# A change to a kernel

A Trainium2 kernel in raw Bass. Each change is traced through the code before it is run; then its result is given, and at the end why.

## The inputs

From the reference program:

~~~python
kernel_name = 'mk_dlrm_tower_d1_rec_r8_9a555a'
~~~

The reference program's inputs, by name, type and shape:

~~~text
r_dense_x: float32 [512, 128]
ids: int32 [512, 26]
tbl_0: float32 [125000, 128]
tbl_1: float32 [1000, 128]
tbl_2: float32 [12500, 128]
tbl_3: float32 [12500, 128]
tbl_4: float32 [1250, 128]
tbl_5: float32 [1000, 128]
tbl_6: float32 [1250, 128]
tbl_7: float32 [12500, 128]
tbl_8: float32 [1000, 128]
tbl_9: float32 [1000, 128]
tbl_10: float32 [1000, 128]
tbl_11: float32 [1250, 128]
tbl_12: float32 [1000, 128]
tbl_13: float32 [1000, 128]
tbl_14: float32 [1000, 128]
tbl_15: float32 [12500, 128]
tbl_16: float32 [1000, 128]
tbl_17: float32 [12500, 128]
tbl_18: float32 [1250, 128]
tbl_19: float32 [1000, 128]
tbl_20: float32 [1250, 128]
tbl_21: float32 [12500, 128]
tbl_22: float32 [12500, 128]
tbl_23: float32 [1250, 128]
tbl_24: float32 [1250, 128]
tbl_25: float32 [1000, 128]
W_top1: float32 [479, 512]
b_top1: float32 [512]
W_top2: float32 [512, 256]
b_top2: float32 [256]
W_top3: float32 [256, 1]
~~~

## The kernel

This version passes the check below.

~~~python
from contextlib import ExitStack
import concourse.bass as bass
from concourse import mybir
P = 128
B = 512
D = 128
NTAB = 26
F = NTAB + 1
DENSE = NTAB
PAIRS = F * (F - 1) // 2
N1, N2 = 512, 256
TILES = B // P
S = 32
SLOTS = P // S
BANK = 512
HALF = S // 2
C1, C2 = N1 // P, N2 // P
LOOKUP = [1, 5, 8, 9, 10, 12, 13, 14, 16, 19, 25]
NL = len(LOOKUP)
VOC = 1000
VC = 8
VK = VOC // VC
VM = VK // 16 * 16
VD = 3
ACHUNKS = [2] * NL
ABEFORE = [sum(ACHUNKS[:_k]) for _k in range(NL + 1)]
AWAY = 2
RAW = 3
WARM = 12
ROWB = 3
GATHER = [f for f in range(NTAB) if f not in LOOKUP]
NGA = len(GATHER)
GROUPS = [GATHER[_n:_n + 4] for _n in range(0, NGA, 4)]
NG = len(GROUPS)
ORDER = GATHER + LOOKUP + [DENSE]
SLOT_OF = {f: n for n, f in enumerate(ORDER)}
GROUPS_AFTER = {1: [0], 2: [1], 3: [2], 4: [3], 5: [4], 6: [5], 7: [6], 8: [7], 10: [8]}
FI = F - 1
GSIZE = [3, 3, 3, 3, 3, 3, 4, 4]
GFROM = [sum(GSIZE[:_g]) for _g in range(len(GSIZE))]
GPITCH = [_a + _m for _a, _m in zip(GFROM, GSIZE)]
GAT = [sum(_m * _p for _m, _p in zip(GSIZE[:_g], GPITCH)) for _g in range(len(GSIZE) + 1)]
ZC = 3
ZK = GAT[-1] // ZC
assert ZK * ZC == GAT[-1] and ZK <= P and sum(GSIZE) == FI
AHALF = 5
JHALF = GFROM[AHALF]
def pair_rows():
    row = {(a, b): a * (2 * F - a - 1) // 2 + b - a - 1 for a in range(F) for b in range(a + 1, F)}
    out = [None] * (ZC * P)
    for g, size in enumerate(GSIZE):
        for m in range(size):
            j = GFROM[g] + m + 1
            for i in range(j):
                c, n = divmod(GAT[g] + m * GPITCH[g] + i, ZK)
                out[c * P + n] = row[tuple(sorted((ORDER[i], ORDER[j])))]
    return out
def build(nc, denseT_in, ids, ids_lookup, tables, W1, W2, small, y):
    fp32 = mybir.dt.float32
    fp32r = mybir.dt.float32r
    u32 = mybir.dt.uint32
    i32 = mybir.dt.int32
    i16 = mybir.dt.int16
    ALU = mybir.AluOpType
    ACT = mybir.ActivationFunctionType
    with ExitStack() as ctx:
        def sb(name, shape, dt=fp32):
            return ctx.enter_context(nc.sbuf_tensor(name, shape, dt))
        def ps(name, shape):
            return ctx.enter_context(nc.psum_tensor(name, shape, fp32))
        def sem(name):
            return ctx.enter_context(nc.semaphore(name))
        ids_sb = sb("ids_sb", [P, TILES, NTAB], i32)
        ids_bc = sb("ids_bc", [P, NL, B], i16)
        rows = sb("rows", [P, ROWB, NGA, D])
        ident = sb("ident", [P, P])
        ident_r = sb("ident_r", [P, P], fp32r)
        vnr_i = sb("vnr_i", [P, VC], i32)
        vnr = sb("vnr", [P, VC])
        table_raw = sb("table_raw", [VK, RAW, VC, D])
        table_hi = sb("table_hi", [VK, 2, VC, D], fp32r)
        table_lo = sb("table_lo", [VK, 2, VC, D], fp32r)
        onehot = sb("onehot", [VK, 2, VC, B], fp32r)
        away = sb("away", [VK, 2, AWAY, B])
        featT = sb("featT", [P, TILES, F, P])
        denseT = sb("denseT", [P, TILES, P])
        gramT = sb("gramT", [P, FI, S])
        z = sb("z", [P, 2, GAT[-1]])
        zT = sb("zT", [P, ZC, 2, P])
        w1 = sb("w1", [P, ZC + 1, N1])
        w2 = sb("w2", [P, C1, N2])
        consts = sb("consts", [P, C1 + C2 + C2])
        h1T = sb("h1T", [P, 2, C1, P])
        h2T = sb("h2T", [P, 2, C2, P])
        y_row = sb("y_row", [1, P, TILES])
        b1c, b2c, w3 = consts[:, 0:C1], consts[:, C1:C1 + C2], consts[:, C1 + C2:]
        ps_tp = [ps(f"ps_tp{i}", [P, 4, P]) for i in range(2)]
        ps_gram = ps("ps_gram", [P, 2, BANK])
        ps_z = ps("ps_z", [P, BANK // P, P])
        ps_h1 = [ps(f"ps_h1{i}", [P, TILES, P]) for i in range(2)]
        ps_h2_bank = ps("ps_h2", [P, BANK // P, P])
        vnr_ps = ps_h1[1][0:VK, 0, 0:VC]
        last_z = [ps_tp[0][:, 0, :], ps_z[:, 1, :], ps_gram[:, 0, 0:P]]
        ps_h2 = [ps_h2_bank] * (TILES - 1) + [ps_tp[1]]
        table_bank = [ps_gram[:, k % 2, :] for k in range(NL)]
        ids_in = sem("ids_in")
        bc_in = [sem(f"bc_in_{i}") for i in range(3)]
        dense_in = sem("dense_in")
        dense_used = sem("dense_used")
        w1_in = sem("w1_in")
        w2_in = sem("w2_in")
        small_in = sem("small_in")
        raw_in = [sem(f"raw_in_{i}") for i in range(RAW)]
        ident_zero = sem("ident_zero")
        ident_ready = sem("ident_ready")
        ident_r_ready = sem("ident_r_ready")
        vnr_ready = sem("vnr_ready")
        vnr_copied = sem("vnr_copied")
        rows_in = [[sem(f"rows_in_{t}_{g}") for g in range(len(GROUPS))] for t in range(TILES)]
        hi_done = sem("hi_done")
        lo_done = sem("lo_done")
        onehot_dve = sem("onehot_dve")
        away_done = sem("away_done")
        warm_done = sem("warm_done")
        onehot_act = sem("onehot_act")
        table_done = sem("table_done")
        table_used = sem("table_used")
        group_done = sem("group_done")
        group_used = sem("group_used")
        gram_done = sem("gram_done")
        gramT_done = sem("gramT_done")
        z_done = sem("z_done")
        z_act = sem("z_act")
        ztp_done = sem("ztp_done")
        zT_done = sem("zT_done")
        ztp_last = sem("ztp_last")
        zT_act = sem("zT_act")
        zT_dve = sem("zT_dve")
        h1_done = sem("h1_done")
        h1_relu = sem("h1_relu")
        h2_done = sem("h2_done")
        h2_relu = sem("h2_relu")
        y_done = sem("y_done")
        y_copied = sem("y_copied")
        y_out = sem("y_out")
        def square(g):
            return gramT[:, GFROM[g]:GFROM[g] + GSIZE[g], 0:GPITCH[g]]
        def packed(t, g):
            return z[:, t % 2, GAT[g]:GAT[g + 1]].rearrange("p (j i) -> p j i", i=GPITCH[g])
        def bc_ready(k):
            return bc_in[min(k, 2)], 16
        block = ctx.enter_context(nc.Block())
        @block.sync
        def _(sp):
            def load_table(k):
                src = tables[LOOKUP[k]].rearrange("(k c) d -> k c d", c=VC)
                if k >= RAW:
                    sp.wait_ge(hi_done, k - RAW + 1)
                    sp.wait_ge(lo_done, k - RAW + 1)
                sp.dma_start(table_raw[0:VM, k % RAW], src[0:VM]).then_inc(raw_in[k % RAW], 16)
                sp.dma_start(table_raw[VM:VK, k % RAW], src[VM:VK]).then_inc(raw_in[k % RAW], 16)
            def spread_ids(a, b, sem):
                sp.dma_start(ids_bc[:, a:b, :].rearrange("p k b -> p (k b)"),
                             ids_lookup[:, a * B:b * B].broadcast_to([P, (b - a) * B])).then_inc(sem, 16)
            def load_w1(c):
                sp.dma_start(w1[:, c, :], W1[:, c, :]).then_inc(w1_in, 16)
            def load_w2(c):
                sp.dma_start(w2[:, 2 * c:2 * c + 2, :], W2[:, 2 * c:2 * c + 2, :]).then_inc(w2_in, 16)
            sp.dma_start(ids_sb[:, :, :], ids.rearrange("(p t) f -> p t f", t=TILES)).then_inc(ids_in, 16)
            spread_ids(0, 1, bc_in[0])
            load_table(0)
            spread_ids(1, 2, bc_in[1])
            load_table(1)
            spread_ids(2, NL, bc_in[2])
            load_table(2)
            sp.dma_start(denseT[:, :, :], denseT_in.rearrange("d (t p) -> d t p", p=P)).then_inc(dense_in, 16)
            for c in range(ZC + 1):
                load_table(RAW + c)
                load_w1(c)
            for c in range(C1 // 2):
                load_table(RAW + ZC + 1 + c)
                load_w2(c)
            sp.dma_start(consts[:, :], small).then_inc(small_in, 16)
            for k in range(RAW + ZC + 1 + C1 // 2, NL):
                load_table(k)
            sp.wait_ge(y_copied, TILES)
            sp.dma_start(y.rearrange("(a b) o -> a (b o)", a=1), y_row[:, :, :].rearrange("a p t -> a (p t)")
                         ).then_inc(y_out, 16)
            sp.wait_ge(y_out, 16)
        @block.gpsimd
        def _(pool):
            nc.gpsimd.memset(ident[:, :], 0.0).then_inc(ident_zero, 1)
            nc.gpsimd.iota(vnr_i[:, :], pattern=[[1, VC]], base=0, channel_multiplier=VC).then_inc(vnr_ready, 1)
            pool.wait_ge(ident_zero, 1)
            nc.gpsimd.affine_select(out=ident[:, :], in_=ident[:, :], compare_op=ALU.not_equal, fill=1.0,
                                    base=0, pattern=[[-1, P]], channel_multiplier=1).then_inc(ident_ready, 1)
            pool.wait_ge(ids_in, 16)
            for t in range(TILES):
                if t >= ROWB:
                    pool.wait_ge(group_done, NG * (t - ROWB + 1))
                for n, f in enumerate(GATHER):
                    nc.gpsimd.indirect_dma_start(
                        out=rows[:, t % ROWB, n, :], out_offset=None, in_=tables[f],
                        in_offset=bass.IndirectOffsetOnAxis(ap=ids_sb[:, t, f:f + 1].bitcast(u32), axis=0),
                    ).then_inc(rows_in[t][n // 4], 16)
        @block.tensor
        def _(pe):
            def keep_busy(count, bank=ps_z):
                for _ in range(count):
                    nc.tensor.matmul(bank[:, 0:ZC, :], ident_r[:, :],
                                     ident_r[:, :].rearrange("k (o p) -> k o p", o=1).broadcast_to([P, ZC, P]),
                                     start=True, stop=True)
            def lookup(k):
                if k >= 2:
                    pe.wait_ge(table_used, k - 1)
                pe.wait_ge(hi_done, k + 1)
                for n in range(2 * VC):
                    part, c = (n // VC, n % VC) if k == 0 else (n % 2, n // 2)
                    if c in (0, VD) and part == 0:
                        pe.wait_ge(onehot_dve, 2 * k + c // VD + 1)
                    if c >= VC - ACHUNKS[k] and part == 0:
                        pe.wait_ge(onehot_act, ABEFORE[k + 1] - VC + c + 1)
                    if n == (VC if k == 0 else 1):
                        pe.wait_ge(lo_done, k + 1)
                    last = nc.tensor.matmul(table_bank[k][:, :], (table_hi, table_lo)[part][:, k % 2, c, :],
                                            onehot[:, k % 2, c, :], start=n == 0, stop=n == 2 * VC - 1)
                last.then_inc(table_done, 1)
            def transpose_group(n):
                t, g = n // NG, n % NG
                if n >= 2:
                    pe.wait_ge(group_used, n - 1)
                pe.wait_ge(rows_in[t][g], 16 * len(GROUPS[g]))
                for k in range(len(GROUPS[g])):
                    last = nc.tensor.transpose(ps_tp[n % 2][:, k, :], rows[:, t % ROWB, 4 * g + k, :], ident[:, :])
                last.then_inc(group_done, 1)
            def gram(t, bank):
                if bank == 0:
                    pe.wait_ge(group_used, NG * (t + 1))
                    pe.wait_ge(table_used, NL)
                    pe.wait_ge(dense_used, 1)
                    if t >= 1:
                        pe.wait_ge(gramT_done, t)
                for k in range(HALF):
                    for s in range(SLOTS):
                        p = s * S + bank * HALF + k
                        last = nc.tensor.matmul(ps_gram[s * S:s * S + FI, bank, k * FI:(k + 1) * FI], featT[:, t, 0:FI, p],
                                                featT[:, t, 1:F, p], start=True, stop=True, tile_position=(0, s * S))
                last.then_inc(gram_done, 1)
            def transpose_z(t):
                pe.wait_ge(z_done, t + 1)
                if t >= 1:
                    pe.wait_ge(zT_done, t)
                for c in range(ZC):
                    last = nc.tensor.transpose(ps_z[0:ZK, c, :], z[:, t % 2, c * ZK:(c + 1) * ZK], ident[:, :])
                last.then_inc(ztp_done, 1)
            def transpose_last_z(c):
                t = TILES - 1
                if c == 0:
                    pe.wait_ge(z_act, AHALF)
                else:
                    pe.wait_ge(z_done, t + c)
                if c == 1:
                    pe.wait_ge(zT_done, t)
                nc.tensor.transpose(last_z[c][0:ZK], z[:, t % 2, c * ZK:(c + 1) * ZK], ident[:, :]).then_inc(ztp_last, 1)
            def layer1_dense(t, half):
                if t == 0:
                    pe.wait_ge(w1_in, 16 * (ZC + 1))
                    pe.wait_ge(table_done, NL)
                else:
                    pe.wait_ge(h1_relu, C1 * (t - 1) + C1 // 2 * (half + 1))
                for n in range(C1 // 2):
                    m = slice((half * C1 // 2 + n) * P, (half * C1 // 2 + n + 1) * P)
                    nc.tensor.matmul(ps_h1[half][:, n, :], w1[:, ZC, m], denseT[:, t, :], start=n == 0, stop=False)
            def layer1_pairs(t, half, c):
                for n in range(C1 // 2):
                    m = slice((half * C1 // 2 + n) * P, (half * C1 // 2 + n + 1) * P)
                    last = nc.tensor.matmul(ps_h1[half][:, n, :], w1[0:ZK, c, m], zT[0:ZK, c, t % 2, :],
                                            start=False, stop=n == C1 // 2 - 1 and c == ZC - 1)
                if c == ZC - 1:
                    last.then_inc(h1_done, 1)
            def dense(t):
                layer1_dense(t, 0)
                layer1_dense(t, 1)
            def pairs(t):
                pe.wait_ge(zT_done, t + 1)
                for half in range(2):
                    for c in range(ZC):
                        layer1_pairs(t, half, c)
            def layer2(t, chunks=range(C1)):
                if t == 0:
                    pe.wait_ge(w2_in, 16 * C1 // 2)
                elif t < TILES - 1 and chunks[0] == 0:
                    pe.wait_ge(y_copied, t)
                for c in chunks:
                    pe.wait_ge(h1_relu, C1 * t + c + 1)
                    for n in range(C2):
                        last = nc.tensor.matmul(ps_h2[t][:, n, :], w2[:, c, n * P:(n + 1) * P], h1T[:, t % 2, c, :],
                                                start=c == 0 and n == 0, stop=c == C1 - 1 and n == C2 - 1)
                if chunks[-1] == C1 - 1:
                    last.then_inc(h2_done, 1)
            def layer3(t):
                pe.wait_ge(h2_relu, C2 * (t + 1))
                for c in range(C2):
                    last = nc.tensor.matmul(ps_h2[t][0:1, C2, :], w3[:, c:c + 1], h2T[:, t % 2, c, :],
                                            start=c == 0, stop=c == C2 - 1)
                last.then_inc(y_done, 1)
            pe.wait_ge(ident_r_ready, 1)
            keep_busy(WARM)
            pe.wait_ge(ident_ready, 1)
            for k in range(NL):
                lookup(k)
                for n in GROUPS_AFTER.get(k, []):
                    transpose_group(n)
            gram(0, 0)
            transpose_group(2 * NG + 1)
            gram(0, 1)
            dense(0)
            gram(1, 0)
            transpose_z(0)
            pairs(0)
            gram(1, 1)
            layer2(0)
            transpose_group(2 * NG + 2)
            transpose_z(1)
            dense(1)
            layer3(0)
            pairs(1)
            transpose_group(2 * NG + 3)
            layer2(1)
            gram(2, 0)
            layer3(1)
            transpose_group(3 * NG)
            gram(2, 1)
            dense(2)
            transpose_group(3 * NG + 1)
            transpose_z(2)
            pairs(2)
            layer2(2)
            transpose_group(3 * NG + 2)
            layer3(2)
            dense(3)
            pe.wait_ge(y_copied, TILES - 1)
            keep_busy(12, ps_h2_bank)
            transpose_group(3 * NG + 3)
            t = TILES - 1
            gram(t, 0)
            gram(t, 1)
            keep_busy(6, ps_h2_bank)
            for c in range(ZC):
                transpose_last_z(c)
                if c == 1:
                    pe.wait_ge(zT_act, 1)
                    layer1_pairs(t, 0, 0)
                    layer1_pairs(t, 1, 0)
            for c in range(1, ZC):
                pe.wait_ge(zT_dve, c)
                for half in range(2):
                    layer1_pairs(t, half, c)
            layer2(t)
            layer3(t)
        @block.scalar
        def _(act):
            def split_hi(k):
                act.wait_ge(raw_in[k % RAW], 32 * (k // RAW + 1))
                if k >= 2:
                    act.wait_ge(table_done, k - 1)
                nc.scalar.copy(table_hi[:, k % 2], table_raw[:, k % RAW]).then_inc(hi_done, 1)
            def write_away(k):
                act.wait_ge(*bc_ready(k))
                if k >= 2:
                    act.wait_ge(onehot_act, ABEFORE[k - 1])
                for a in range(ACHUNKS[k]):
                    c = VC - ACHUNKS[k] + a
                    nc.scalar.activation(away[:, k % 2, a, :], ids_bc[0:VK, k, :], ACT.Abs,
                                         scale=-1.0, bias=vnr[0:VK, c:c + 1]).then_inc(away_done, 1)
            def write_onehot(k):
                if k >= 2:
                    act.wait_ge(table_done, k - 1)
                for a in range(ACHUNKS[k]):
                    act.wait_ge(away_done, ABEFORE[k] + a + 1)
                    nc.scalar.activation(onehot[:, k % 2, VC - ACHUNKS[k] + a, :], away[:, k % 2, a, :], ACT.Relu,
                                         scale=-1.0, bias=1.0).then_inc(onehot_act, 1)
            def copy_table(k):
                act.wait_ge(table_done, k + 1)
                nc.scalar.copy(featT[:, :, SLOT_OF[LOOKUP[k]], :],
                               table_bank[k].rearrange("d (t p) -> d t p", p=P)).then_inc(table_used, 1)
            def copy_dense():
                act.wait_ge(dense_in, 16)
                nc.scalar.copy(featT[:, :, SLOT_OF[DENSE], :], denseT[:, :, :]).then_inc(dense_used, 1)
            def copy_group(n):
                t, g = n // NG, n % NG
                m = len(GROUPS[g])
                act.wait_ge(group_done, n + 1)
                nc.scalar.copy(featT[:, t, 4 * g:4 * g + m, :], ps_tp[n % 2][:, 0:m, :]).then_inc(group_used, 1)
            def relu1(t, half):
                if t == 0:
                    act.wait_ge(small_in, 16)
                act.wait_ge(h1_done, 2 * t + half + 1)
                for n in range(half * C1 // 2, (half + 1) * C1 // 2):
                    nc.scalar.activation(h1T[:, t % 2, n, :], ps_h1[n // 2][:, n % 2, :], ACT.Relu,
                                         bias=b1c[:, n:n + 1]).then_inc(h1_relu, 1)
            def relu2(t):
                act.wait_ge(h2_done, t + 1)
                for n in range(C2):
                    nc.scalar.activation(h2T[:, t % 2, n, :], ps_h2[t][:, n, :], ACT.Relu,
                                         bias=b2c[:, n:n + 1]).then_inc(h2_relu, 1)
            act.wait_ge(vnr_copied, 1)
            nc.scalar.activation(away[:, 0, 0, 0:VC], vnr[0:VK, :], ACT.Abs).then_inc(warm_done, 1)
            act.wait_ge(warm_done, 1)
            write_away(0)
            write_onehot(0)
            split_hi(0)
            write_away(1)
            split_hi(1)
            for k in range(1, NL):
                write_onehot(k)
                if k == 2:
                    copy_dense()
                if k + 1 < NL:
                    write_away(k + 1)
                    split_hi(k + 1)
                copy_table(k - 1)
                for n in GROUPS_AFTER.get(k - 1, []):
                    copy_group(n)
            copy_table(NL - 1)
            copy_group(2 * NG)
            copy_group(2 * NG + 1)
            for t in range(2):
                for half in range(2):
                    relu1(t, half)
                if t == 0:
                    relu2(0)
                    copy_group(2 * NG + 2)
            copy_group(2 * NG + 3)
            relu2(1)
            copy_group(3 * NG)
            copy_group(3 * NG + 1)
            for half in range(2):
                relu1(2, half)
            relu2(2)
            copy_group(3 * NG + 2)
            copy_group(3 * NG + 3)
            t = TILES - 1
            act.wait_ge(gramT_done, t + 1)
            act.wait_ge(ztp_done, t - 1)
            for g in range(AHALF):
                nc.scalar.copy(packed(t, g), square(g)).then_inc(z_act, 1)
            act.wait_ge(ztp_last, 1)
            act.wait_ge(h1_done, 2 * (t - 1))
            nc.scalar.copy(zT[0:ZK, 0, t % 2, :], last_z[0][0:ZK]).then_inc(zT_act, 1)
            relu1(t, 0)
            relu1(t, 1)
            relu2(t)
        @block.vector
        def _(dve):
            def split_lo(k):
                dve.wait_ge(hi_done, k + 1)
                if k >= 2:
                    dve.wait_ge(table_done, k - 1)
                nc.vector.tensor_tensor(table_lo[:, k % 2], table_raw[:, k % RAW], table_hi[:, k % 2].bitcast(fp32),
                                        ALU.subtract).then_inc(lo_done, 1)
            def write_onehot(k, c):
                dve.wait_ge(*bc_ready(k))
                if k >= 2:
                    dve.wait_ge(table_done, k - 1)
                end = VD if c == 0 else VC - ACHUNKS[k]
                part = [VK, end - c, B]
                nc.vector.tensor_tensor(
                    onehot[:, k % 2, c:end, :],
                    ids_bc[0:VK, k, :].rearrange("k (o b) -> k o b", o=1).broadcast_to(part),
                    vnr_ps[:, c:end].rearrange("k (c o) -> k c o", o=1).broadcast_to(part),
                    ALU.is_equal).then_inc(onehot_dve, 1)
            def table(k):
                write_onehot(k, 0)
                split_lo(k)
                write_onehot(k, VD)
            def transpose_gram(t, low=0, high=FI):
                dve.wait_ge(gram_done, 2 * (t + 1))
                if t >= 1:
                    dve.wait_ge(z_done, t)
                nc.vector.transpose(gramT[:, low:high, :],
                                    ps_gram[:, :, 0:HALF * FI].rearrange("p b (q j) -> p j b q", j=FI)[:, low:high]
                                    ).then_inc(gramT_done, 1)
            def pack_pairs(t, groups=range(len(GSIZE))):
                dve.wait_ge(gramT_done, min(t, TILES - 1) + (2 if t == TILES - 1 else 1))
                if t >= 2:
                    dve.wait_ge(ztp_done, t - 1)
                for g in groups:
                    last = nc.vector.tensor_copy(packed(t, g), square(g))
                last.then_inc(z_done, 1)
            def copy_zT(t):
                dve.wait_ge(ztp_done, t + 1)
                if t >= 2:
                    dve.wait_ge(h1_done, 2 * (t - 1))
                nc.vector.tensor_copy(zT[0:ZK, :, t % 2, :], ps_z[0:ZK, 0:ZC, :]).then_inc(zT_done, 1)
            def copy_last_zT(c):
                t = TILES - 1
                dve.wait_ge(ztp_last, c + 1)
                dve.wait_ge(h1_done, 2 * (t - 1))
                nc.vector.tensor_copy(zT[0:ZK, c, t % 2, :], last_z[c][0:ZK]).then_inc(zT_dve, 1)
            def copy_y(t):
                dve.wait_ge(y_done, t + 1)
                nc.vector.tensor_copy(y_row[:, :, t], ps_h2[t][0:1, C2, :]).then_inc(y_copied, 1)
            dve.wait_ge(vnr_ready, 1)
            nc.vector.tensor_copy(vnr[:, :], vnr_i[:, :]).then_inc(vnr_copied, 1)
            nc.vector.tensor_copy(vnr_ps, vnr_i[0:VK, :]).then_inc(vnr_copied, 1)
            dve.wait_ge(ident_ready, 1)
            nc.vector.tensor_copy(ident_r[:, :], ident[:, :]).then_inc(ident_r_ready, 1)
            dve.wait_ge(vnr_copied, 2)
            write_onehot(0, 0)
            write_onehot(0, VD)
            split_lo(0)
            for k in range(1, NL):
                table(k)
            for t in range(2):
                transpose_gram(t)
                pack_pairs(t)
                copy_zT(t)
            copy_y(0)
            copy_y(1)
            transpose_gram(2)
            pack_pairs(2)
            copy_zT(2)
            copy_y(2)
            transpose_gram(TILES - 1, 0, JHALF)
            transpose_gram(TILES - 1, JHALF, FI)
            pack_pairs(TILES - 1, range(AHALF, AHALF + 2))
            pack_pairs(TILES - 1, range(AHALF + 2, len(GSIZE)))
            copy_last_zT(1)
            copy_last_zT(2)
            copy_y(TILES - 1)
_INS = ["denseT", "ids", "ids_lookup"] + [f"tbl_{i}" for i in range(NTAB)] + ["W1", "W2", "small"]
def kernel(**inputs):
    import numpy as _np
    import concourse.bacc as _bacc
    from concourse import mybir as _mybir
    from concourse.bass_utils import run_bass_kernel_spmd as _run
    a = {name: _np.ascontiguousarray(value) for name, value in inputs.items()}
    a["denseT"] = a["r_dense_x"].reshape(P, TILES, D).transpose(2, 1, 0).reshape(D, B)
    by_feature = a["ids"].reshape(P, TILES, NTAB).transpose(2, 1, 0)[_np.array(LOOKUP)]
    a["ids_lookup"] = _np.ascontiguousarray(by_feature).view(_np.int16).reshape(1, NL * B, 2)[:, :, 0]
    rows = pair_rows()
    w1 = _np.zeros(((ZC + 1) * P, N1), _np.float32)
    kept = _np.array([n for n, r in enumerate(rows) if r is not None])
    w1[kept] = a["W_top1"][_np.array([r for r in rows if r is not None])]
    w1[ZC * P:] = a["W_top1"][PAIRS:]
    a["W1"] = w1.reshape(ZC + 1, P, N1).transpose(1, 0, 2)
    a["W2"] = a["W_top2"].reshape(C1, P, N2).transpose(1, 0, 2)
    a["small"] = _np.concatenate([a["b_top1"].reshape(C1, P).T, a["b_top2"].reshape(C2, P).T,
                                  a["W_top3"].reshape(C2, P).T], axis=1)
    nc = _bacc.Bacc("TRN2", target_bir_lowering=False, num_devices=1)
    arrays, aps = {}, []
    for name in _INS:
        x = _np.ascontiguousarray(a[name])
        arrays[f"in_{name}"] = x
        aps.append(nc.dram_tensor(f"in_{name}", x.shape, _mybir.dt.from_np(x.dtype), kind="ExternalInput").ap())
    y = nc.dram_tensor("out_y", (B, 1), _mybir.dt.float32, kind="ExternalOutput").ap()
    build(nc, aps[0], aps[1], aps[2], aps[3:3 + NTAB], *aps[3 + NTAB:], y)
    r = _run(nc, [arrays], core_ids=[0])
    return r.results[0]["out_y"]
~~~

## The check

Each version is built for the chip and then run in the instruction-level simulator with its race detector on. The run must end, and the outputs must be finite and agree with the reference within bounds. A version can fail by a data race, a semaphore race, a deadlock, NaN or inf, wrong values, a read of memory that it has not written, or a refusal by the build. The simulator fills memory that was never written with NaN and refuses most reads of bytes that still belong to an earlier tile.

## Change 1, to the kernel above

~~~diff
--- before.py
+++ after.py
@@ -17,6 +17,8 @@
 C1, C2 = N1 // P, N2 // P
 LOOKUP = [1, 5, 8, 9, 10, 12, 13, 14, 16, 19, 25]
 NL = len(LOOKUP)
+FULL = 9
+LATER_T = 1
 VOC = 1000
 VC = 8
 VK = VOC // VC
@@ -28,13 +30,17 @@
 RAW = 3
 WARM = 12
 ROWB = 3
-GATHER = [f for f in range(NTAB) if f not in LOOKUP]
+RUN = 4
+GATHER = [f for f in range(NTAB) if f not in LOOKUP] + LOOKUP[FULL:]
 NGA = len(GATHER)
-GROUPS = [GATHER[_n:_n + 4] for _n in range(0, NGA, 4)]
-NG = len(GROUPS)
-ORDER = GATHER + LOOKUP + [DENSE]
+ORDER = GATHER + LOOKUP[:FULL] + [DENSE]
 SLOT_OF = {f: n for n, f in enumerate(ORDER)}
-GROUPS_AFTER = {1: [0], 2: [1], 3: [2], 4: [3], 5: [4], 6: [5], 7: [6], 8: [7], 10: [8]}
+GROUPS = [[4, 4, 4, 3, 2], [4, 4, 4, 3], [4, 4, 4, 3], [4, 4, 4, 2, 1]]
+GROUP_AT = [(_t, _g, sum(GROUPS[_t][:_g]), _m) for _t in range(TILES) for _g, _m in enumerate(GROUPS[_t])]
+FIRST = [sum(len(_g) for _g in GROUPS[:_t]) for _t in range(TILES + 1)]
+GROUPS_AFTER = {1: [0], 2: [1], 3: [2], 4: [3, 4], 6: [5], 7: [6], 8: [7]}
+def first_tile(k):
+    return 0 if k < FULL else LATER_T
 FI = F - 1
 GSIZE = [3, 3, 3, 3, 3, 3, 4, 4]
 GFROM = [sum(GSIZE[:_g]) for _g in range(len(GSIZE))]
@@ -55,7 +61,7 @@
                 c, n = divmod(GAT[g] + m * GPITCH[g] + i, ZK)
                 out[c * P + n] = row[tuple(sorted((ORDER[i], ORDER[j])))]
     return out
-def build(nc, denseT_in, ids, ids_lookup, tables, W1, W2, small, y):
+def build(nc, denseT_in, ids, ids_lookup, tables, W1, W2, b1, b2w3_in, y):
     fp32 = mybir.dt.float32
     fp32r = mybir.dt.float32r
     u32 = mybir.dt.uint32
@@ -82,27 +88,29 @@
         table_lo = sb("table_lo", [VK, 2, VC, D], fp32r)
         onehot = sb("onehot", [VK, 2, VC, B], fp32r)
         away = sb("away", [VK, 2, AWAY, B])
-        featT = sb("featT", [P, TILES, F, P])
+        featT = sb("featT", [P, TILES, P // RUN, F, RUN])
         denseT = sb("denseT", [P, TILES, P])
         gramT = sb("gramT", [P, FI, S])
         z = sb("z", [P, 2, GAT[-1]])
         zT = sb("zT", [P, ZC, 2, P])
         w1 = sb("w1", [P, ZC + 1, N1])
         w2 = sb("w2", [P, C1, N2])
-        consts = sb("consts", [P, C1 + C2 + C2])
+        b1c = sb("b1c", [P, C1])
+        b2w3 = sb("b2w3", [P, 2, N2])
         h1T = sb("h1T", [P, 2, C1, P])
-        h2T = sb("h2T", [P, 2, C2, P])
-        y_row = sb("y_row", [1, P, TILES])
-        b1c, b2c, w3 = consts[:, 0:C1], consts[:, C1:C1 + C2], consts[:, C1 + C2:]
+        h2b = sb("h2b", [P, N2])
+        h2w = sb("h2w", [P, N2])
+        y_sb = sb("y_sb", [P, TILES])
         ps_tp = [ps(f"ps_tp{i}", [P, 4, P]) for i in range(2)]
         ps_gram = ps("ps_gram", [P, 2, BANK])
         ps_z = ps("ps_z", [P, BANK // P, P])
         ps_h1 = [ps(f"ps_h1{i}", [P, TILES, P]) for i in range(2)]
-        ps_h2_bank = ps("ps_h2", [P, BANK // P, P])
+        ps_h2_bank = ps("ps_h2", [P, BANK])
         vnr_ps = ps_h1[1][0:VK, 0, 0:VC]
         last_z = [ps_tp[0][:, 0, :], ps_z[:, 1, :], ps_gram[:, 0, 0:P]]
-        ps_h2 = [ps_h2_bank] * (TILES - 1) + [ps_tp[1]]
-        table_bank = [ps_gram[:, k % 2, :] for k in range(NL)]
+        ps_h2 = [ps_h2_bank[:, 0:N2]] * (TILES - 1) + [ps_tp[1][:, 0:2, :].rearrange("p a b -> p (a b)")]
+        later_bank = [ps_h2_bank, ps_z[:, :, :].rearrange("d c p -> d (c p)")]
+        table_bank = [ps_gram[:, k % 2, :] for k in range(FULL)] + later_bank
         ids_in = sem("ids_in")
         bc_in = [sem(f"bc_in_{i}") for i in range(3)]
         dense_in = sem("dense_in")
@@ -116,7 +124,7 @@
         ident_r_ready = sem("ident_r_ready")
         vnr_ready = sem("vnr_ready")
         vnr_copied = sem("vnr_copied")
-        rows_in = [[sem(f"rows_in_{t}_{g}") for g in range(len(GROUPS))] for t in range(TILES)]
+        rows_in = [[sem(f"rows_in_{t}_{g}") for g in range(len(GROUPS[t]))] for t in range(TILES)]
         hi_done = sem("hi_done")
         lo_done = sem("lo_done")
         onehot_dve = sem("onehot_dve")
@@ -139,9 +147,8 @@
         h1_done = sem("h1_done")
         h1_relu = sem("h1_relu")
         h2_done = sem("h2_done")
-        h2_relu = sem("h2_relu")
-        y_done = sem("y_done")
-        y_copied = sem("y_copied")
+        h2_biased = sem("h2_biased")
+        y_ready = sem("y_ready")
         y_out = sem("y_out")
         def square(g):
             return gramT[:, GFROM[g]:GFROM[g] + GSIZE[g], 0:GPITCH[g]]
@@ -180,12 +187,13 @@
             for c in range(C1 // 2):
                 load_table(RAW + ZC + 1 + c)
                 load_w2(c)
-            sp.dma_start(consts[:, :], small).then_inc(small_in, 16)
+            sp.dma_start(b1c[:, :], b1).then_inc(small_in, 16)
+            sp.dma_start(b2w3[:, :, :].rearrange("p a n -> p (a n)"), b2w3_in.broadcast_to([P, 2 * N2])).then_inc(small_in, 16)
             for k in range(RAW + ZC + 1 + C1 // 2, NL):
                 load_table(k)
-            sp.wait_ge(y_copied, TILES)
-            sp.dma_start(y.rearrange("(a b) o -> a (b o)", a=1), y_row[:, :, :].rearrange("a p t -> a (p t)")
-                         ).then_inc(y_out, 16)
+            sp.wait_ge(y_ready, TILES)
+            with nc.allow_non_contiguous_dma(reason="four results of a sample row are 16 bytes"):
+                sp.dma_start(y.rearrange("(p t) o -> p (t o)", t=TILES), y_sb[:, :]).then_inc(y_out, 16)
             sp.wait_ge(y_out, 16)
         @block.gpsimd
         def _(pool):
@@ -197,22 +205,29 @@
             pool.wait_ge(ids_in, 16)
             for t in range(TILES):
                 if t >= ROWB:
-                    pool.wait_ge(group_done, NG * (t - ROWB + 1))
-                for n, f in enumerate(GATHER):
-                    nc.gpsimd.indirect_dma_start(
-                        out=rows[:, t % ROWB, n, :], out_offset=None, in_=tables[f],
-                        in_offset=bass.IndirectOffsetOnAxis(ap=ids_sb[:, t, f:f + 1].bitcast(u32), axis=0),
-                    ).then_inc(rows_in[t][n // 4], 16)
+                    pool.wait_ge(group_done, FIRST[t - ROWB + 1])
+                for g, count in enumerate(GROUPS[t]):
+                    at = sum(GROUPS[t][:g])
+                    for n in range(at, at + count):
+                        f = GATHER[n]
+                        nc.gpsimd.indirect_dma_start(
+                            out=rows[:, t % ROWB, n, :], out_offset=None, in_=tables[f],
+                            in_offset=bass.IndirectOffsetOnAxis(ap=ids_sb[:, t, f:f + 1].bitcast(u32), axis=0),
+                        ).then_inc(rows_in[t][g], 16)
         @block.tensor
         def _(pe):
+            h2_thirds = ps_h2_bank[:, :].rearrange("p (c n) -> p c n", n=P)
             def keep_busy(count, bank=ps_z):
                 for _ in range(count):
                     nc.tensor.matmul(bank[:, 0:ZC, :], ident_r[:, :],
                                      ident_r[:, :].rearrange("k (o p) -> k o p", o=1).broadcast_to([P, ZC, P]),
                                      start=True, stop=True)
             def lookup(k):
-                if k >= 2:
+                if 2 <= k < FULL:
                     pe.wait_ge(table_used, k - 1)
+                elif k == FULL + 1:
+                    pe.wait_ge(zT_done, 1)
+                at = first_tile(k) * P
                 pe.wait_ge(hi_done, k + 1)
                 for n in range(2 * VC):
                     part, c = (n // VC, n % VC) if k == 0 else (n % 2, n // 2)
@@ -222,32 +237,34 @@
                         pe.wait_ge(onehot_act, ABEFORE[k + 1] - VC + c + 1)
                     if n == (VC if k == 0 else 1):
                         pe.wait_ge(lo_done, k + 1)
-                    last = nc.tensor.matmul(table_bank[k][:, :], (table_hi, table_lo)[part][:, k % 2, c, :],
-                                            onehot[:, k % 2, c, :], start=n == 0, stop=n == 2 * VC - 1)
+                    last = nc.tensor.matmul(table_bank[k][:, at:B], (table_hi, table_lo)[part][:, k % 2, c, :],
+                                            onehot[:, k % 2, c, at:B], start=n == 0, stop=n == 2 * VC - 1)
                 last.then_inc(table_done, 1)
             def transpose_group(n):
-                t, g = n // NG, n % NG
+                t, g, at, m = GROUP_AT[n]
                 if n >= 2:
                     pe.wait_ge(group_used, n - 1)
-                pe.wait_ge(rows_in[t][g], 16 * len(GROUPS[g]))
-                for k in range(len(GROUPS[g])):
-                    last = nc.tensor.transpose(ps_tp[n % 2][:, k, :], rows[:, t % ROWB, 4 * g + k, :], ident[:, :])
+                pe.wait_ge(rows_in[t][g], 16 * m)
+                for k in range(m):
+                    last = nc.tensor.transpose(ps_tp[n % 2][:, k, :], rows[:, t % ROWB, at + k, :], ident[:, :])
                 last.then_inc(group_done, 1)
             def gram(t, bank):
                 if bank == 0:
-                    pe.wait_ge(group_used, NG * (t + 1))
-                    pe.wait_ge(table_used, NL)
+                    pe.wait_ge(group_used, FIRST[t + 1])
+                    pe.wait_ge(table_used, FULL if t < LATER_T else NL)
                     pe.wait_ge(dense_used, 1)
                     if t >= 1:
                         pe.wait_ge(gramT_done, t)
                 for k in range(HALF):
                     for s in range(SLOTS):
                         p = s * S + bank * HALF + k
-                        last = nc.tensor.matmul(ps_gram[s * S:s * S + FI, bank, k * FI:(k + 1) * FI], featT[:, t, 0:FI, p],
-                                                featT[:, t, 1:F, p], start=True, stop=True, tile_position=(0, s * S))
+                        last = nc.tensor.matmul(ps_gram[s * S:s * S + FI, bank, k * FI:(k + 1) * FI], featT[:, t, p // RUN, 0:FI, p % RUN],
+                                                featT[:, t, p // RUN, 1:F, p % RUN], start=True, stop=True, tile_position=(0, s * S))
                 last.then_inc(gram_done, 1)
             def transpose_z(t):
                 pe.wait_ge(z_done, t + 1)
+                if t == 1:
+                    pe.wait_ge(table_used, NL)
                 if t >= 1:
                     pe.wait_ge(zT_done, t)
                 for c in range(ZC):
@@ -265,7 +282,8 @@
             def layer1_dense(t, half):
                 if t == 0:
                     pe.wait_ge(w1_in, 16 * (ZC + 1))
-                    pe.wait_ge(table_done, NL)
+                    if half == 1:
+                        pe.wait_ge(table_done, NL)
                 else:
                     pe.wait_ge(h1_relu, C1 * (t - 1) + C1 // 2 * (half + 1))
                 for n in range(C1 // 2):
@@ -281,71 +299,72 @@
             def dense(t):
                 layer1_dense(t, 0)
                 layer1_dense(t, 1)
-            def pairs(t):
+            def pairs(t, half):
                 pe.wait_ge(zT_done, t + 1)
-                for half in range(2):
-                    for c in range(ZC):
-                        layer1_pairs(t, half, c)
-            def layer2(t, chunks=range(C1)):
+                for c in range(ZC):
+                    layer1_pairs(t, half, c)
+            def layer2(t):
                 if t == 0:
                     pe.wait_ge(w2_in, 16 * C1 // 2)
-                elif t < TILES - 1 and chunks[0] == 0:
-                    pe.wait_ge(y_copied, t)
-                for c in chunks:
+                    pe.wait_ge(table_used, FULL + 1)
+                elif t < TILES - 1:
+                    pe.wait_ge(y_ready, t)
+                else:
+                    pe.wait_ge(group_used, FIRST[TILES])
+                    nc.tensor.matmul(ps_h2[t], ident[:, :], b2w3[:, 0, :], start=True, stop=False)
+                for c in range(C1):
                     pe.wait_ge(h1_relu, C1 * t + c + 1)
-                    for n in range(C2):
-                        last = nc.tensor.matmul(ps_h2[t][:, n, :], w2[:, c, n * P:(n + 1) * P], h1T[:, t % 2, c, :],
-                                                start=c == 0 and n == 0, stop=c == C1 - 1 and n == C2 - 1)
-                if chunks[-1] == C1 - 1:
-                    last.then_inc(h2_done, 1)
-            def layer3(t):
-                pe.wait_ge(h2_relu, C2 * (t + 1))
-                for c in range(C2):
-                    last = nc.tensor.matmul(ps_h2[t][0:1, C2, :], w3[:, c:c + 1], h2T[:, t % 2, c, :],
-                                            start=c == 0, stop=c == C2 - 1)
-                last.then_inc(y_done, 1)
+                    last = nc.tensor.matmul(ps_h2[t], h1T[:, t % 2, c, :], w2[:, c, :],
+                                            start=c == 0 and t < TILES - 1, stop=c == C1 - 1)
+                last.then_inc(h2_done, 1)
             pe.wait_ge(ident_r_ready, 1)
             keep_busy(WARM)
             pe.wait_ge(ident_ready, 1)
-            for k in range(NL):
+            for k in range(FULL):
                 lookup(k)
                 for n in GROUPS_AFTER.get(k, []):
                     transpose_group(n)
             gram(0, 0)
-            transpose_group(2 * NG + 1)
+            lookup(FULL)
+            transpose_group(FIRST[2] - 1)
             gram(0, 1)
-            dense(0)
+            layer1_dense(0, 0)
+            transpose_group(FIRST[2])
+            transpose_z(0)
+            pairs(0, 0)
+            transpose_group(FIRST[2] + 1)
+            lookup(FULL + 1)
+            layer1_dense(0, 1)
+            pairs(0, 1)
             gram(1, 0)
-            transpose_z(0)
-            pairs(0)
+            layer2(0)
+            transpose_group(FIRST[2] + 2)
+            dense(1)
             gram(1, 1)
-            layer2(0)
-            transpose_group(2 * NG + 2)
+            transpose_group(FIRST[2] + 3)
             transpose_z(1)
-            dense(1)
-            layer3(0)
-            pairs(1)
-            transpose_group(2 * NG + 3)
+            transpose_group(FIRST[3])
+            pairs(1, 0)
+            pairs(1, 1)
+            gram(2, 0)
             layer2(1)
-            gram(2, 0)
-            layer3(1)
-            transpose_group(3 * NG)
+            transpose_group(FIRST[3] + 1)
             gram(2, 1)
             dense(2)
-            transpose_group(3 * NG + 1)
             transpose_z(2)
-            pairs(2)
+            transpose_group(FIRST[3] + 2)
+            pairs(2, 0)
+            pairs(2, 1)
+            transpose_group(FIRST[3] + 3)
             layer2(2)
-            transpose_group(3 * NG + 2)
-            layer3(2)
             dense(3)
-            pe.wait_ge(y_copied, TILES - 1)
-            keep_busy(12, ps_h2_bank)
-            transpose_group(3 * NG + 3)
+            pe.wait_ge(y_ready, TILES - 1)
+            keep_busy(4, h2_thirds)
+            transpose_group(FIRST[3] + 4)
             t = TILES - 1
             gram(t, 0)
             gram(t, 1)
-            keep_busy(6, ps_h2_bank)
+            keep_busy(6, h2_thirds)
             for c in range(ZC):
                 transpose_last_z(c)
                 if c == 1:
@@ -357,7 +376,6 @@
                 for half in range(2):
                     layer1_pairs(t, half, c)
             layer2(t)
-            layer3(t)
         @block.scalar
         def _(act):
             def split_hi(k):
@@ -369,77 +387,82 @@
                 act.wait_ge(*bc_ready(k))
                 if k >= 2:
                     act.wait_ge(onehot_act, ABEFORE[k - 1])
+                at = first_tile(k) * P
                 for a in range(ACHUNKS[k]):
                     c = VC - ACHUNKS[k] + a
-                    nc.scalar.activation(away[:, k % 2, a, :], ids_bc[0:VK, k, :], ACT.Abs,
+                    nc.scalar.activation(away[:, k % 2, a, at:B], ids_bc[0:VK, k, at:B], ACT.Abs,
                                          scale=-1.0, bias=vnr[0:VK, c:c + 1]).then_inc(away_done, 1)
             def write_onehot(k):
                 if k >= 2:
                     act.wait_ge(table_done, k - 1)
+                at = first_tile(k) * P
                 for a in range(ACHUNKS[k]):
                     act.wait_ge(away_done, ABEFORE[k] + a + 1)
-                    nc.scalar.activation(onehot[:, k % 2, VC - ACHUNKS[k] + a, :], away[:, k % 2, a, :], ACT.Relu,
+                    nc.scalar.activation(onehot[:, k % 2, VC - ACHUNKS[k] + a, at:B], away[:, k % 2, a, at:B], ACT.Relu,
                                          scale=-1.0, bias=1.0).then_inc(onehot_act, 1)
             def copy_table(k):
+                t = first_tile(k)
                 act.wait_ge(table_done, k + 1)
-                nc.scalar.copy(featT[:, :, SLOT_OF[LOOKUP[k]], :],
-                               table_bank[k].rearrange("d (t p) -> d t p", p=P)).then_inc(table_used, 1)
+                nc.scalar.copy(featT[:, t:TILES, :, SLOT_OF[LOOKUP[k]], :].rearrange("d t p r -> d (t p) r"),
+                               table_bank[k][:, t * P:B].rearrange("d (p r) -> d p r", r=RUN)).then_inc(table_used, 1)
             def copy_dense():
                 act.wait_ge(dense_in, 16)
-                nc.scalar.copy(featT[:, :, SLOT_OF[DENSE], :], denseT[:, :, :]).then_inc(dense_used, 1)
+                nc.scalar.copy(featT[:, :, :, SLOT_OF[DENSE], :].rearrange("d t p r -> d (t p) r"),
+                               denseT[:, :, :].rearrange("d t (p r) -> d (t p) r", r=RUN)).then_inc(dense_used, 1)
             def copy_group(n):
-                t, g = n // NG, n % NG
-                m = len(GROUPS[g])
+                t, g, at, m = GROUP_AT[n]
                 act.wait_ge(group_done, n + 1)
-                nc.scalar.copy(featT[:, t, 4 * g:4 * g + m, :], ps_tp[n % 2][:, 0:m, :]).then_inc(group_used, 1)
+                nc.scalar.copy(featT[:, t, :, at:at + m, :].rearrange("d p f r -> d f p r"),
+                               ps_tp[n % 2][:, 0:m, :].rearrange("d f (p r) -> d f p r", r=RUN)).then_inc(group_used, 1)
             def relu1(t, half):
                 if t == 0:
-                    act.wait_ge(small_in, 16)
+                    act.wait_ge(small_in, 32)
                 act.wait_ge(h1_done, 2 * t + half + 1)
                 for n in range(half * C1 // 2, (half + 1) * C1 // 2):
                     nc.scalar.activation(h1T[:, t % 2, n, :], ps_h1[n // 2][:, n % 2, :], ACT.Relu,
                                          bias=b1c[:, n:n + 1]).then_inc(h1_relu, 1)
-            def relu2(t):
-                act.wait_ge(h2_done, t + 1)
-                for n in range(C2):
-                    nc.scalar.activation(h2T[:, t % 2, n, :], ps_h2[t][:, n, :], ACT.Relu,
-                                         bias=b2c[:, n:n + 1]).then_inc(h2_relu, 1)
             act.wait_ge(vnr_copied, 1)
             nc.scalar.activation(away[:, 0, 0, 0:VC], vnr[0:VK, :], ACT.Abs).then_inc(warm_done, 1)
             act.wait_ge(warm_done, 1)
             write_away(0)
+            split_hi(0)
             write_onehot(0)
-            split_hi(0)
             write_away(1)
             split_hi(1)
-            for k in range(1, NL):
+            for k in range(1, FULL):
                 write_onehot(k)
                 if k == 2:
                     copy_dense()
-                if k + 1 < NL:
-                    write_away(k + 1)
-                    split_hi(k + 1)
+                write_away(k + 1)
+                split_hi(k + 1)
                 copy_table(k - 1)
                 for n in GROUPS_AFTER.get(k - 1, []):
                     copy_group(n)
-            copy_table(NL - 1)
-            copy_group(2 * NG)
-            copy_group(2 * NG + 1)
-            for t in range(2):
-                for half in range(2):
-                    relu1(t, half)
-                if t == 0:
-                    relu2(0)
-                    copy_group(2 * NG + 2)
-            copy_group(2 * NG + 3)
-            relu2(1)
-            copy_group(3 * NG)
-            copy_group(3 * NG + 1)
-            for half in range(2):
-                relu1(2, half)
-            relu2(2)
-            copy_group(3 * NG + 2)
-            copy_group(3 * NG + 3)
+            write_onehot(FULL)
+            copy_table(FULL - 1)
+            for n in GROUPS_AFTER[FULL - 1]:
+                copy_group(n)
+            write_away(FULL + 1)
+            split_hi(FULL + 1)
+            write_onehot(FULL + 1)
+            copy_table(FULL)
+            copy_group(FIRST[2] - 1)
+            copy_group(FIRST[2])
+            relu1(0, 0)
+            copy_group(FIRST[2] + 1)
+            copy_table(FULL + 1)
+            relu1(0, 1)
+            copy_group(FIRST[2] + 2)
+            copy_group(FIRST[2] + 3)
+            copy_group(FIRST[3])
+            relu1(1, 0)
+            relu1(1, 1)
+            copy_group(FIRST[3] + 1)
+            copy_group(FIRST[3] + 2)
+            relu1(2, 0)
+            relu1(2, 1)
+            copy_group(FIRST[3] + 3)
+            copy_group(FIRST[3] + 4)
             t = TILES - 1
             act.wait_ge(gramT_done, t + 1)
             act.wait_ge(ztp_done, t - 1)
@@ -450,7 +473,6 @@
             nc.scalar.copy(zT[0:ZK, 0, t % 2, :], last_z[0][0:ZK]).then_inc(zT_act, 1)
             relu1(t, 0)
             relu1(t, 1)
-            relu2(t)
         @block.vector
         def _(dve):
             def split_lo(k):
@@ -463,11 +485,12 @@
                 dve.wait_ge(*bc_ready(k))
                 if k >= 2:
                     dve.wait_ge(table_done, k - 1)
+                at = first_tile(k) * P
                 end = VD if c == 0 else VC - ACHUNKS[k]
-                part = [VK, end - c, B]
+                part = [VK, end - c, B - at]
                 nc.vector.tensor_tensor(
-                    onehot[:, k % 2, c:end, :],
-                    ids_bc[0:VK, k, :].rearrange("k (o b) -> k o b", o=1).broadcast_to(part),
+                    onehot[:, k % 2, c:end, at:B],
+                    ids_bc[0:VK, k, at:B].rearrange("k (o b) -> k o b", o=1).broadcast_to(part),
                     vnr_ps[:, c:end].rearrange("k (c o) -> k c o", o=1).broadcast_to(part),
                     ALU.is_equal).then_inc(onehot_dve, 1)
             def table(k):
@@ -498,9 +521,19 @@
                 dve.wait_ge(ztp_last, c + 1)
                 dve.wait_ge(h1_done, 2 * (t - 1))
                 nc.vector.tensor_copy(zT[0:ZK, c, t % 2, :], last_z[c][0:ZK]).then_inc(zT_dve, 1)
-            def copy_y(t):
-                dve.wait_ge(y_done, t + 1)
-                nc.vector.tensor_copy(y_row[:, :, t], ps_h2[t][0:1, C2, :]).then_inc(y_copied, 1)
+            def finish(t):
+                dve.wait_ge(h2_done, t + 1)
+                if t == 0:
+                    dve.wait_ge(small_in, 32)
+                src = ps_h2[t]
+                if t < TILES - 1:
+                    if t >= 1:
+                        dve.wait_ge(y_ready, t)
+                    nc.vector.tensor_tensor(h2b[:, :], ps_h2[t], b2w3[:, 0, :], ALU.add).then_inc(h2_biased, 1)
+                    dve.wait_ge(h2_biased, t + 1)
+                    src = h2b[:, :]
+                nc.vector.scalar_tensor_tensor(h2w[:, :], src, 0.0, b2w3[:, 1, :], op0=ALU.max, op1=ALU.mult,
+                                               accum_out=y_sb[:, t:t + 1]).then_inc(y_ready, 1)
             dve.wait_ge(vnr_ready, 1)
             nc.vector.tensor_copy(vnr[:, :], vnr_i[:, :]).then_inc(vnr_copied, 1)
             nc.vector.tensor_copy(vnr_ps, vnr_i[0:VK, :]).then_inc(vnr_copied, 1)
@@ -510,26 +543,29 @@
             write_onehot(0, 0)
             write_onehot(0, VD)
             split_lo(0)
-            for k in range(1, NL):
+            for k in range(1, FULL + 1):
                 table(k)
-            for t in range(2):
-                transpose_gram(t)
-                pack_pairs(t)
-                copy_zT(t)
-            copy_y(0)
-            copy_y(1)
+            transpose_gram(0)
+            pack_pairs(0)
+            copy_zT(0)
+            table(FULL + 1)
+            finish(0)
+            transpose_gram(1)
+            pack_pairs(1)
+            copy_zT(1)
+            finish(1)
             transpose_gram(2)
             pack_pairs(2)
             copy_zT(2)
-            copy_y(2)
+            finish(2)
             transpose_gram(TILES - 1, 0, JHALF)
             transpose_gram(TILES - 1, JHALF, FI)
             pack_pairs(TILES - 1, range(AHALF, AHALF + 2))
             pack_pairs(TILES - 1, range(AHALF + 2, len(GSIZE)))
             copy_last_zT(1)
             copy_last_zT(2)
-            copy_y(TILES - 1)
-_INS = ["denseT", "ids", "ids_lookup"] + [f"tbl_{i}" for i in range(NTAB)] + ["W1", "W2", "small"]
+            finish(TILES - 1)
+_INS = ["denseT", "ids", "ids_lookup"] + [f"tbl_{i}" for i in range(NTAB)] + ["W1", "W2", "b1", "b2w3"]
 def kernel(**inputs):
     import numpy as _np
     import concourse.bacc as _bacc
@@ -546,8 +582,8 @@
     w1[ZC * P:] = a["W_top1"][PAIRS:]
     a["W1"] = w1.reshape(ZC + 1, P, N1).transpose(1, 0, 2)
     a["W2"] = a["W_top2"].reshape(C1, P, N2).transpose(1, 0, 2)
-    a["small"] = _np.concatenate([a["b_top1"].reshape(C1, P).T, a["b_top2"].reshape(C2, P).T,
-                                  a["W_top3"].reshape(C2, P).T], axis=1)
+    a["b1"] = a["b_top1"].reshape(C1, P).T
+    a["b2w3"] = _np.concatenate([a["b_top2"], a["W_top3"][:, 0]]).reshape(1, 2 * N2)
     nc = _bacc.Bacc("TRN2", target_bir_lowering=False, num_devices=1)
     arrays, aps = {}, []
     for name in _INS:
~~~

### Trace

1. The diff, hunk by hunk.
 - Constants: `FULL = 9`, `LATER_T = 1`, `RUN = 4`; `GATHER` grows by `LOOKUP[9:]` = [19, 25]; `GROUPS` becomes per tile, with `GROUP_AT`, `FIRST` and a new `GROUPS_AFTER`.
 - Inputs: `small` is split into `b1` and `b2w3_in`.
 - SBUF: `featT` becomes [P, 4, 32, 27, 4]; `consts`, `h2T`, `y_row` go; `b1c`, `b2w3`, `h2b`, `h2w`, `y_sb` come.
 - PSUM: `ps_h2` is 256 columns of one bank (tile 3: `ps_tp[1]`); tables 9 and 10 land in `ps_h2_bank` and `ps_z`.
 - Semaphores: `h2_biased` and `y_ready` replace `h2_relu`, `y_done`, `y_copied`.
 - SP: two small loads; `y` stored from `y_sb`. Pool: gathers loop per tile groups.
 - PE: lookups 9 and 10 move, dense/pairs are split by half, layer 2 is reoriented, layer 3 goes. ACT: new order, no `relu2`. DVE: `finish` replaces `copy_y`, `table(10)` moves.

2. Index counts. `GATHER` has 15 + 2 = 17 entries; tile 0 groups sum to 17, tiles 1 to 3 to 15 each. `FIRST` = [0, 5, 9, 13, 18]. `ORDER` = 17 + 9 + 1 = 27. Slots 15 and 16 (features 19, 25) are filled for tile 0 by group 4 (at 15, m 2), and for tiles 1..3 by `copy_table(9)` and `copy_table(10)` from `t = first_tile(k)`. Every feature slot of every tile has one writer. `pair_rows` uses the same `ORDER`.

3. New `featT` layout. `copy_table` merges (t p): tile stride is 32·27·4 = 3456 and p stride 108, and 32·108 = 3456, so the merge holds. Sample p sits at `p // RUN`, `p % RUN`, as `gram` reads it. `copy_group` has three free dims on each side, f p r, matching. Steps of four elements are later dims along the partition, which the Trainium skill's SBUF page allows.

4. Space. Per-partition bytes: ids 416 + 11264, rows 3·17·512 = 26112, identities 1024, vnr 64, tables 12288 + 16384, onehot 32768, away 8192, featT 55296, denseT 2048, gramT 3328, z 3048, zT 3072, w1 8192, w2 4096, h1T 4096, new small ones 4128. Total 195816 against about 212992 usable. PSUM stays at eight banks.

5. Does the group chain stall? PE order of n: 0,1,2,3,4 during lookups 1..4, 5,6,7 after lookups 6,7,8, then 8..17. ACT copies in the same order. `transpose_group(4)` needs `group_used` 3; ACT copies group 2 in iteration k = 4, after `copy_table(3)`, and the `split_hi(5)` of that iteration needs `table_done` 4. No circle. `lookup(5)` needs `table_used` 4, which that same iteration gives.

6. `gram(0, 0)` waits `group_used` 5 and `table_used` 9. ACT after the loop does `write_onehot(9)` (table_done 8) then `copy_table(8)` (table_done 9), so 9 arrives without any later PE work. Both `ps_gram` banks are then free of tables.

7. `lookup(9)` writes `ps_h2_bank[:, 128:512]` with no `table_used` wait. Nothing used that bank earlier. Its operands: hi_done 10 from `split_hi(9)` in ACT iteration k = 8, DVE `table(9)` inside `range(1, FULL + 1)`, `onehot_act` 20 after `write_onehot(9)`. All precede it. Only columns 128..511 of `away` and `onehot` are written, and only those are read. `layer2(0)` overwrites the bank after `table_used` 10, counted in ACT order, so `copy_table(9)` has finished.

8. `lookup(10)` writes `ps_z` after `zT_done` 1, so DVE's `copy_zT(0)` has read it. It needs DVE's `table(10)`, placed right after `copy_zT(0)`. That copy needs `transpose_z(0)`, issued earlier on PE. ACT's `split_hi(10)` and `write_onehot(10)` need `table_done` 9 and sit before `copy_table(9)`. The next `ps_z` writer is `transpose_z(1)`, with `pe.wait_ge(table_used, NL)`. Ordered both ways.

9. Could `layer1_dense(0, 0)` without the table wait trample `vnr_ps`? That lives in `ps_h1[1]`; half 0 writes `ps_h1[0]`. Half 1 keeps `pe.wait_ge(table_done, NL)`, and lookup 10 waited for all 22 `onehot_dve` increments. No bank is shared during the reads.

10. Middle trip. ACT: copies 8, 9, `relu1(0,0)`, 10, `copy_table(10)`, `relu1(0,1)`, 11, 12, 13, `relu1(1,*)`, 14, 15, `relu1(2,*)`, 16, 17. PE issues transpose 9 and `pairs(0,0)`, 10, `lookup(10)`, `pairs(0,1)`, `gram(1,0)`, `layer2(0)`, 11, `dense(1)`, `gram(1,1)`, 12, `transpose_z(1)`, 13, `pairs(1)`. Each ACT item has its producer earlier on PE. `gram(1,0)` needs `group_used` 9 and `table_used` 11, both reachable. Transpose 13 needs `group_used` 12; copy 11 follows `relu1(0,1)`, whose `h1_done` 2 is earlier.

11. DVE alongside: `finish(0)` needs `h2_done` 1, and `layer2(0)` precedes `gram(1,1)`, so `transpose_gram(1)` behind it still gets `gram_done` 4. `finish(1)` needs `layer2(1)`, which waits `y_ready` 1 from `finish(0)`. `transpose_z(2)` needs `z_done` 3, after `finish(1)`, already fed. `finish(2)` gives `y_ready` 3 before `keep_busy(4, h2_thirds)` rewrites that bank.

12. Removed waits. `y_copied` guarded `ps_h2`; `pe.wait_ge(y_ready, t)` replaces it. `h2b` is rewritten after `dve.wait_ge(y_ready, t)`; the read-back waits `h2_biased` t + 1, which covers the same-engine read-after-write the VectorE page warns about. `h2w` in `finish(3)` has no own wait, yet `h2_done` 4 follows PE's wait on `y_ready` 3.

13. Layer 2 arithmetic: `h1T` chunk stationary [128, 128 samples], `w2[:, c, :]` moving 256 columns, giving samples × 256. For t = 3, `ident` times the broadcast bias with `start=True` seeds the sum through PE, then four `start=False` matmuls add. `ps_tp[1]` held group 17; `group_used` 18 frees it. `b2w3` is loaded by then: ACT's `small_in` 32 precedes h1_relu. Bias, max 0, times w3 follow.

14. `accum_out` on `scalar_tensor_tensor`: is it a sum? The Trainium skill does not say what the reduction is for this op; the name and use suggest a sum of products into column t. Each call has at most one PSUM input, the legal count. `y` row index p·4 + t agrees with `ids` "(p t) f". `small_in` 32 is the total of exactly two DMAs, so no partial count meets it.

15. Pool: for t = 3 it waits `group_done` 5 = all tile-0 transposes, so `rows` slot 0 is free. Each semaphore `rows_in[t][g]` gets 16·m, as PE waits. `load_table(9)` and `load_table(10)` wait hi/lo 7 and 8, reachable.

16. The tail: `last_z[0]` in `ps_tp[0]` was group 16, copied before `gram(3,0)`; `last_z[2]` waits z_done 5 after both gram transposes. ACT's relu on `ps_h1` follows `h1_done` 7 and 8.

17. No fault stands. The riskiest new access is lookup 10 in `ps_z`, closed by `pe.wait_ge(zT_done, 1)` and `pe.wait_ge(table_used, NL)`; the unsettled point is the `accum_out` semantics. The forecast is a pass.

Verdict before the run: it passes the check (chance of passing: 86 in 100).

### Result

The version passed the check. It also gave the right result on a Trainium2 chip.

## Why change 1 passed

A near version deadlocked:

~~~text
DeadlockException: Deadlock detected!
simulate(): machine quiescent with 15 timeline(s) still parked — deadlock:
  Core 0: PE waits for an instruction of its own.
  Core 0: PE is stuck at I-726 (Matmult, kernel.py:290): table_done (Sem141) is 10 and must be >= 11. PE I-783 (Matmult, kernel.py:240) would add 1, but comes 46 instructions after this wait, on the same engine.
  Core 0: DVE is stuck at I-1673 (TensorCopy, kernel.py:514): ztp_done (Sem149) is 0 and must be >= 1. PE I-741 (Matmult, kernel.py:271) would add 1, but comes 12 instructions after I-726, where PE is stuck; 2 more instructions would add to it.
[cut]
~~~

From that version to this one:

~~~diff
--- before.py
+++ after.py
@@ -283,5 +283,6 @@
                 if t == 0:
                     pe.wait_ge(w1_in, 16 * (ZC + 1))
-                    pe.wait_ge(table_done, NL)
+                    if half == 1:
+                        pe.wait_ge(table_done, NL)
                 else:
                     pe.wait_ge(h1_relu, C1 * (t - 1) + C1 // 2 * (half + 1))
@@ -299,9 +300,8 @@
                 layer1_dense(t, 0)
                 layer1_dense(t, 1)
-            def pairs(t):
+            def pairs(t, half):
                 pe.wait_ge(zT_done, t + 1)
-                for half in range(2):
-                    for c in range(ZC):
-                        layer1_pairs(t, half, c)
+                for c in range(ZC):
+                    layer1_pairs(t, half, c)
             def layer2(t):
                 if t == 0:
@@ -329,12 +329,14 @@
             transpose_group(FIRST[2] - 1)
             gram(0, 1)
-            dense(0)
+            layer1_dense(0, 0)
             transpose_group(FIRST[2])
             transpose_z(0)
-            pairs(0)
+            pairs(0, 0)
             transpose_group(FIRST[2] + 1)
             lookup(FULL + 1)
+            layer1_dense(0, 1)
+            pairs(0, 1)
+            gram(1, 0)
             layer2(0)
-            gram(1, 0)
             transpose_group(FIRST[2] + 2)
             dense(1)
@@ -343,5 +345,6 @@
             transpose_z(1)
             transpose_group(FIRST[3])
-            pairs(1)
+            pairs(1, 0)
+            pairs(1, 1)
             gram(2, 0)
             layer2(1)
@@ -351,5 +354,6 @@
             transpose_z(2)
             transpose_group(FIRST[3] + 2)
-            pairs(2)
+            pairs(2, 0)
+            pairs(2, 1)
             transpose_group(FIRST[3] + 3)
             layer2(2)
@@ -446,7 +450,7 @@
             copy_group(FIRST[2])
             relu1(0, 0)
-            relu1(0, 1)
             copy_group(FIRST[2] + 1)
             copy_table(FULL + 1)
+            relu1(0, 1)
             copy_group(FIRST[2] + 2)
             copy_group(FIRST[2] + 3)
~~~

The easiest place to break was PE's order around `lookup(FULL + 1)`, which now comes after `gram(0, 1)`. The eleventh `table_done` increment comes only from that call, so no wait for `NL` = 11 may stand before it on PE.

The near version called `dense(0)` there, and `layer1_dense(0, 0)` ran `pe.wait_ge(table_done, NL)`. PE stopped at I-726 with `table_done` at 10. The increment, I-783, was 46 instructions later on the same engine. DVE waited for `ztp_done`, whose producer I-741 also lay behind I-726. The message names both waits. A queue stuck on its own later increment cannot proceed: the message and the code show this rule.

Here `if half == 1:` limits the wait, and `layer1_dense(0, 1)` follows `lookup(FULL + 1)`. Half 0 needs no such wait: it writes `ps_h1[0]`, while `vnr_ps`, still read by DVE's `table(FULL + 1)`, lies in `ps_h1[1]`. Half 1 writes that bank, and `lookup(10)` waits for `onehot_dve` 22, DVE's last read of `vnr_ps`.

In the starting kernel the same wait was harmless because all lookups preceded `dense(0)`.

The trace in hindsight. The forecast was right. Step 9 decided it for the data: half 0 writes `ps_h1[0]`, and half 1 follows all 22 `onehot_dve` increments. Steps 8 and 10 trace the order around lookup 10. The near fault, PE waiting for its own later `table_done`, is never named, and step 10's PE list leaves out both tile-0 `layer1_dense` calls, so the main risk is closed only in part.

The space total of 195816 bytes, `FIRST`, and the group and semaphore counts agree with the code.

Step 14 rested on a guess that `accum_out` sums; the correct outputs in the simulator and on the chip settle that for this use.

To carry over. When a producer call is moved later on an engine's queue, look for every wait on its semaphore's full count that now stands before it on that queue, and check which banks each such wait protected before narrowing it.
